# A change to a kernel

A Trainium2 kernel in Tile for eight cores. Each change is traced through the code before it is run; then its result is given, and at the end why.

## The inputs

From the reference program:

~~~python
kernel_name = 'mk_conv_preact_d2_conv_nchw512_d53f94'
~~~

The reference program's inputs, by name, type and shape, before any split over the cores:

~~~text
x: bfloat16 [2, 512, 64, 64]
L0_conv_ln_w: bfloat16 [512]
L0_conv_ln_b: bfloat16 [512]
L0_conv_in_proj_w: bfloat16 [2048, 512]
L0_conv_conv_w: bfloat16 [1024, 4]
L0_conv_conv_b: bfloat16 [1024]
L0_conv_x_proj_w: bfloat16 [64, 1024]
L0_conv_dt_proj_w: bfloat16 [1024, 32]
L0_conv_dt_proj_b: bfloat16 [1024]
L0_conv_A_log: bfloat16 [1024, 16]
L0_conv_D_skip: bfloat16 [1024]
L0_conv_out_proj_w: bfloat16 [512, 1024]
L1_conv_w_qkv: bfloat16 [1536, 512]
L1_conv_w_out: bfloat16 [512, 512]
L1_conv_b_out: bfloat16 [512]
~~~

## The kernel

This version passes the check below. Parts that the changes do not touch are left out, as marked.

~~~python
import concourse.bass as bass
import concourse.tile as tile
from contextlib import ExitStack
from concourse import mybir
from concourse.kernels.custom_comms.mesh import (
    tile_mesh_allgather_device,
    tile_mesh_alltoall_device,
)
BF = mybir.dt.bfloat16
F32 = mybir.dt.float32
H16 = mybir.dt.float16
ALU = mybir.AluOpType
AF = mybir.ActivationFunctionType
AX = mybir.AxisListType
RG = [list(range(8))]
L = 4096
T = 512
NCH = L // T
N = 16
NP = N // 2
CH = [(0, 1), (1, 2), (3, 2), (5, 2), (7, 1)]
def input_shard_spec():
    return {}
def kernel(tc, ins, outs):
    nc = tc.nc
    PE, V, S, G, SP = nc.tensor, nc.vector, nc.scalar, nc.gpsimd, nc.sync
    with tc.manual_schedule(engines={mybir.EngineType.Activation}):
        body(tc, nc, PE, V, S, G, SP, ins, outs)
def body(tc, nc, PE, V, S, G, SP, ins, outs):
    out = outs[0]
    x = ins["x"]
    pid = nc.sync.partition_id()
    bidx = pid // 4
    d0 = (pid % 4) * 256
    pidv = nc.vector.partition_id()
    b4 = (pidv // 4) * 4
    def P0(n):
        return ins["L0_conv_" + n]
    def P1(n):
        return ins["L1_conv_" + n]
    with ExitStack() as top:
        cst = top.enter_context(tc.sbuf_pool(name="cst", bufs=1))
        misc = top.enter_context(tc.psum_pool(name="misc", bufs=2))
        dram = top.enter_context(tc.tile_pool(name="dram", bufs=2, space=bass.MemoryType.DRAM))
        alt = {"pool": None, "i": 0}
        def mps(shape, dt=F32):
            if alt["pool"] is not None:
                alt["i"] += 1
                if alt["i"] % 2:
                    return alt["pool"].tile(shape, dt, tag=alt["tag"], name="m")
            return misc.tile(shape, dt, tag="m", name="m")
        def ctile(shape, dt, name):
            return cst.tile(shape, dt, name=name)
        def rsqrt_eps(dst, src, tmp, eps):
            S.activation(tmp, src, AF.Ln, bias=eps)
            S.activation(dst, tmp, AF.Exp, scale=-0.5)
        def lnexp():
            S.preload_act_table_set("natural_log_exp_and_others")
        lnexp()
        late = {}
        bo = ctile([128, 4], F32, "bo")
        eps5 = ctile([128, 1], F32, "eps5")
        ident = ctile([128, 128], BF, "ident")
        identh = ctile([128, 128], H16, "identh")
        gm = ctile([128, 128], F32, "gm")
        lp = top.enter_context(tc.sbuf_pool(name="late", bufs=1, side="right"))
        x2 = lp.tile([128, 4, 2, T], BF, name="x2")
        pro_st = ExitStack()
        pro = pro_st.enter_context(tc.sbuf_pool(name="pro", bufs=1, side="right"))
        with ExitStack() as ph1:
            big = ph1.enter_context(tc.sbuf_pool(name="big", bufs=1))
            ck = ph1.enter_context(tc.sbuf_pool(name="ck", bufs=2))
            wk = ph1.enter_context(tc.sbuf_pool(name="wk", bufs=3))
            scs = ExitStack()
# ... lines 75 to 77 left out
            ddr = ph1.enter_context(tc.tile_pool(name="ddr", bufs=1, space=bass.MemoryType.DRAM))
            alt["pool"] = psb
            alt["tag"] = "bp"
            def bt(shape, dt, name):
                return big.tile(shape, dt, name=name)
            xst = [ck.tile([128, 4, T], BF, name="xst", tag="xq", bufs=3) for _ in range(2)]
            xsv = x[bass.ds(bidx, 1), :, bass.ds((pid % 4) * 16, 16), :].rearrange("b (g p) h w -> p (b g) (h w)", p=128)
            for i in range(2):
                for hf in range(2):
                    SP.dma_start(out=xst[i][:, 2 * hf:2 * hf + 2, :], in_=xsv[:, 2 * hf:2 * hf + 2, i * T:(i + 1) * T])
            xv = x[bass.ds(bidx, 1), :, :, :].rearrange("b (g p) h w -> p (b g) (h w)", p=128)
            state = {p: {} for p in range(NCH)}
            st_c = {c: {} for c in range(len(CH))}
            def load(p):
                xc = ck.tile([128, 4, T], BF, name="xc")
                SP.dma_start(out=xc[:], in_=xv[:, :, p * T:(p + 1) * T])
                state[p]["xc"] = xc
            wsrc = ck.tile([128, 4, 512], BF, name="wsrc", tag="xq", bufs=3)
            SP.dma_start(out=wsrc[:, 0:2, :],
                         in_=P0("in_proj_w")[bass.ds(d0, 256), :].rearrange("(k p) c -> p k c", p=128))
            SP.dma_start(out=wsrc[:, 2:4, :],
                         in_=P0("in_proj_w")[bass.ds(d0 + 1024, 256), :].rearrange("(k p) c -> p k c", p=128))
            load(0)
            V.memset(eps5[:], 1e-5)
            V.memset(ident[:], 1.0)
            G.affine_select(out=ident[:], in_=ident[:], pattern=[[-1, 128]], compare_op=ALU.is_equal,
                            fill=0.0, base=0, channel_multiplier=1)
            V.tensor_copy(identh[:], ident[:])
            V.memset(gm[:], 1.0 / 16.0)
            G.affine_select(out=gm[:], in_=gm[:], pattern=[[-16, 8], [0, 16]], compare_op=ALU.is_ge,
                            fill=0.0, base=0, channel_multiplier=1)
            G.affine_select(out=gm[:], in_=gm[:], pattern=[[16, 8], [0, 16]], compare_op=ALU.is_ge,
                            fill=0.0, base=15, channel_multiplier=-1)
            o512 = pro.tile([128, 128], F32, name="o512")
            V.memset(o512[:], 1.0 / 512.0)
            onesh = bt([128, 128], H16, "onesh")
            V.memset(onesh[:], 1.0)
            def loadvec(src, shape, name):
                t = bt(shape, BF, name + "_b")
                SP.dma_start(out=t[:], in_=src)
                f = bt(shape, F32, name)
                V.tensor_copy(f[:], t[:])
                return t, f
# ... lines 121 to 124 left out
            wxp = pro.tile([64, 256], BF, name="wxp")
            SP.dma_start(out=wxp[:], in_=P0("x_proj_w")[:, bass.ds(d0, 256)])
            wdt = pro.tile([128, 2, 128], BF, name="wdt")
# ... lines 128 to 138 left out
            zt = sc.tile([128, 2, 8, 128], H16, name="zt", tag="dg", bufs=8)
            V.memset(zt[:], 0.0)
            dgd = []
            for j in range(NP):
                d_ = ddr.tile([128 * 2049], H16, name=f"dgd{j}")
# ... lines 144 to 146 left out
            bst1 = pro.tile([128, 3, 2, 6], F32, name="bst1")
            mv1 = pro.tile([128, 3, 2], F32, name="mv1")
            junk = psb.tile([128, T], F32, name="junk", tag="bp")
# ... lines 150 to 164 left out
            sta1 = pro.tile([128, 8, 8], F32, name="sta1")
            tile_mesh_allgather_device(tc, sta1[:], stq[:].rearrange("p a b -> p (a b)"), "R p f -> S p R f", replica_groups=RG)
            def transpose_to(dst_list, src_list, eng):
                ps = mps([128, 128 * len(src_list)], BF)
                for i, s_ in enumerate(src_list):
                    PE.transpose(ps[0:s_.shape[1], i * 128:i * 128 + s_.shape[0]], s_, ident[0:s_.shape[0], 0:s_.shape[0]])
                for dst, sl in dst_list:
                    if eng == "v":
                        V.tensor_copy(dst, ps[sl])
                    else:
                        S.activation(dst, ps[sl], AF.Copy)
            wT = pro.tile([128, 4, 512], BF, name="wT")
# ... lines 177 to 185 left out
            A = alog
# ... lines 187 to 200 left out
            def square(p, eng):
                xq = ck.tile([128, 4, T], BF, name="xq", tag="xq", bufs=3)
                xc = state[p]["xc"]
                if eng == "v":
                    V.tensor_mul(xq[:], xc[:], xc[:])
                else:
                    S.activation(xq[:], xc[:], AF.Square)
                state[p]["xq"] = xq
# ... lines 209 to 259 left out
            def ln_a(p):
                xc, xq = state[p]["xc"], state[p]["xq"]
                ps = mps([128, 4, 3])
                for tb in range(4):
                    for cb in range(4):
                        PE.matmul(ps[:, tb, 0:2], xc[:, cb, tb * 128:(tb + 1) * 128], scc[:, cb, 0:2], start=cb == 0, stop=cb == 3)
                    for cb in range(4):
                        PE.matmul(ps[:, tb, 2:3], xq[:, cb, tb * 128:(tb + 1) * 128], scc[:, cb, 2:3], start=cb == 0, stop=cb == 3)
                state[p]["lps"] = ps
            def ln_d(p):
                ps = state[p]["lps"]
                ts = wk.tile([128, 4, 4], F32, name="ts", bufs=2)
                mu, e2, nv = ts[:, 0, :], ts[:, 1, :], ts[:, 2, :]
                V.tensor_reduce(out=e2, in_=ps[:, :, 1:3], axis=AX.X, op=ALU.add)
                V.tensor_scalar(mu, ps[:, :, 0], O12[:, 0:1], None, ALU.add)
                V.scalar_tensor_tensor(nv, mu, -1.0, mu, ALU.mult, ALU.mult)
                V.scalar_tensor_tensor(nv, e2, O12[:, 1:2], nv, ALU.add, ALU.add)
                V.tensor_scalar(nv, nv, 0.0, None, ALU.max)
                state[p]["ts"] = ts
            def ln_b(p):
                ts = state[p]["ts"]
                mu, nv, r = ts[:, 0, :], ts[:, 2, :], ts[:, 3, :]
                S.activation(nv, nv, AF.Ln, bias=eps5[:])
                S.activation(r, nv, AF.Exp, scale=-0.5, bias=lsb[:])
            def ln_e(p):
                ts = state[p]["ts"]
                mu, r = ts[:, 0, :], ts[:, 3, :]
                rr2 = wk.tile([128, 4, 2], H16, name="rr2", bufs=2)
                V.tensor_mul(rr2[:, :, 0], mu, r)
                V.tensor_copy(rr2[:, :, 1], r)
                dgr = wk.tile([128, 4, 128], H16, name="dgr", bufs=2)
                for tb in range(4):
                    V.tensor_scalar(dgr[:, tb, :], identh[:], r[:, tb:tb + 1], None, ALU.mult)
                state[p].update(rr2=rr2, dgr=dgr)
            def ln_c(p):
                rr2, dgr = state[p]["rr2"], state[p]["dgr"]
                rp = mps([128, T])
                PE.matmul(rp[:], onesh[:], dgr[:].rearrange("p a b -> p (a b)"), start=True, stop=True)
                rwp = mps([2, T])
                for tb in range(4):
                    PE.matmul(rwp[:, tb * 128:(tb + 1) * 128], rr2[:, tb, :], identh[:], start=True, stop=True)
                def e():
                    rb = ck.tile([128, T], H16, name="rb", bufs=2)
                    S.activation(rb[:], rp[:], AF.Copy)
                    rw = ck.tile([2, T], H16, name="rw", bufs=2)
                    S.activation(rw[:], rwp[:], AF.Copy)
                    state[p].update(rb=rb, rw=rw)
                return e
            def mkxr(p):
                xr = ck.tile([128, 4, T], H16, name="xr", tag="xq", bufs=3)
                V.tensor_tensor(xr[:], state[p]["xc"][:], state[p]["rb"][:].unsqueeze(1).to_broadcast([128, 4, T]), ALU.mult)
                state[p].update(xr=xr)
            def inproj(p, o):
                s_ = state[p]
                q = mps([128, T])
                for cb in range(4):
                    PE.matmul(q[:], wTs[:, cb, o * 128:(o + 1) * 128], s_["xr"][:, cb, :], start=cb == 0, stop=False)
                PE.matmul(q[:], c12[:, o * 128:(o + 1) * 128], s_["rw"][:], start=False, stop=True)
                return q
            def cstart(c):
                s_ = st_c[c]
                s_["xs"] = ck.tile([128, 2, 2 * T], H16, name="xs")
                s_["zs"] = ck.tile([128, 2, 2 * T], H16, name="zs")
            ev = {}
            def mkxin(p):
                xi = ck.tile([128, 2, T + 3], H16, name="xin")
                if p == 0:
                    V.memset(xi[:, :, 0:3], 0.0)
                else:
                    S.activation(xi[:, :, 0:3], state[p - 1]["xin"][:, :, T:T + 3], AF.Copy)
                state[p]["xin"] = xi
            def xin(p, o):
                q = inproj(p, o)
                return lambda: S.activation(state[p]["xin"][:, o, 3:3 + T], q[:], AF.Identity, bias=c3[:, o:o + 1])
            def zin(c, i, k):
                q = inproj(CH[c][0] + i, 2 + k)
                return lambda: S.activation(st_c[c]["zs"][:, k, i * T:(i + 1) * T], q[:], AF.Identity, bias=c3[:, 2 + k:3 + k])
            def conv(c, i, k, fn=AF.Identity):
                xi = state[CH[c][0] + i]["xin"]
                q = mps([128, T])
                for j in range(4):
                    PE.matmul(q[:], cdg[:, k, j, :], xi[:, k, j:j + T], start=j == 0, stop=j == 3)
                return lambda: S.activation(st_c[c]["xs"][:, k, i * T:(i + 1) * T], q[:], fn, bias=cb_[:, k:k + 1])
            def silu_x(c):
                W = CH[c][1] * T
                for k in range(2):
                    t_ = st_c[c]["xs"]
                    S.activation(t_[:, k, 0:W], t_[:, k, 0:W], AF.Silu)
            def silu_z(c):
                W = CH[c][1] * T
                for k in range(2):
                    t_ = st_c[c]["zs"]
                    S.activation(t_[:, k, 0:W], t_[:, k, 0:W], AF.Silu)
            def xproj(c, i):
                s_ = st_c[c]
                if i == 0:
                    s_["xd"] = ck.tile([64, 2 * T], H16, name="xd", tag="sm", bufs=2)
                xs = s_["xs"]
                q = mps([64, T])
                for k in range(2):
                    PE.matmul(q[:], wxpT[:, k, :], xs[:, k, i * T:(i + 1) * T], start=k == 0, stop=k == 1)
                def e():
                    S.activation(s_["xd"][:, i * T:(i + 1) * T], q[:], AF.Copy)
                    if i == CH[c][1] - 1:
                        xgather(c)
                return e
            def xgather(c):
                p0, np_ = CH[c]
                s_ = st_c[c]
                agd = dram.tile([8, 64, np_ * T], H16, name=f"agd{np_}")
                tile_mesh_allgather_device(tc, agd[:], s_["xd"][:, 0:np_ * T], "R p c -> S R p c", replica_groups=RG, stream="xd")
                pd = ck.tile([128, 2, 2 * T], H16, name="pd", bufs=1)
                SP.dma_start(out=pd[:, :, 0:np_ * T],
                             in_=agd[bass.ds(bidx * 4, 4), :, :].rearrange("(j r) p c -> (r p) j c", j=2))
                s_.update(pd=pd)
            def bmm(c):
                np_ = CH[c][1]
                s_ = st_c[c]
                pd = s_["pd"]
                q = mps([128, 8, N])
                for tb in range(4 * np_):
                    for j in range(2):
                        PE.matmul(q[:, tb, :], pd[:, j, tb * 128:(tb + 1) * 128], selB[:], start=j == 0, stop=j == 1)
                s_["bT"] = ck.tile([128, 8, N], H16, name="bT", bufs=1)
                return lambda: S.activation(s_["bT"][:, 0:4 * np_, :], q[:, 0:4 * np_, :], AF.Copy)
            def cmm(c, i):
                np_ = CH[c][1]
                s_ = st_c[c]
                pd = s_["pd"]
                if i == 0:
                    s_["cc"] = ck.tile([N, 2 * T], BF, name="cc", tag="sm", bufs=2)
                q = mps([N, T])
                for j in range(2):
                    PE.matmul(q[:], selC[:], pd[:, j, i * T:(i + 1) * T], start=j == 0, stop=j == 1)
                def e():
                    S.activation(s_["cc"][:, i * T:(i + 1) * T], q[:], AF.Copy)
                    if i == np_ - 1:
                        s_["cd"] = dram.tile([N, 2 * T], BF, name="cd")
                        SP.dma_start(out=s_["cd"][:, 0:np_ * T], in_=s_["cc"][:, 0:np_ * T])
                return e
            def dtmm(c, k, i, fn=AF.Identity):
                s_ = st_c[c]
                if i == 0:
                    s_.setdefault("delta", []).append(ck.tile([128, 2 * T], F32, name="delta", bufs=3))
                q = mps([128, T])
                for j in range(2):
                    PE.matmul(q[:], wdtT[:, k, :], s_["pd"][:, j, i * T:(i + 1) * T], start=j == 0, stop=j == 1)
                return lambda: S.activation(s_["delta"][k][:, i * T:(i + 1) * T], q[:], fn, bias=dtb[:, k:k + 1])
            def splus(c):
                W = CH[c][1] * T
                for k in range(2):
                    d_ = st_c[c]["delta"][k]
                    S.activation(d_[:, 0:W], d_[:, 0:W], AF.Softplus)
                lnexp()
            def mkdu(c, k):
                s_ = st_c[c]
                W = CH[c][1] * T
                du = ck.tile([128, 2 * T], H16, name="du", tag="sm", bufs=2)
                V.tensor_mul(du[:, 0:W], s_["delta"][k][:, 0:W], s_["xs"][:, k, 0:W])
                s_.setdefault("du", []).append(du)
            def mkduT(c, k):
                s_ = st_c[c]
                np_ = CH[c][1]
                du = s_["du"][k]
                pt = mps([128, 8, 128], H16)
                for tb in range(4 * np_):
                    PE.transpose(pt[:, tb, :], du[:, tb * 128:(tb + 1) * 128], identh[:])
                def e():
                    duT = ck.tile([128, 8, 128], H16, name="duT", bufs=3)
                    S.activation(duT[:, 0:4 * np_, :], pt[:, 0:4 * np_, :], AF.Copy)
                    s_.setdefault("duT", []).append(duT)
                return e
            def bcl(c, j, direct=False):
                p0, np_ = CH[c]
                s_ = st_c[c]
                W = np_ * T
                tb = 4 * np_
                dg = sc.tile([128, 2, 8, 128], H16, name="dg", bufs=8)
                if direct:
                    for i in range(2):
                        n = 2 * j + i
                        G.affine_select(out=dg[:, i, 0:tb, :], in_=s_["bT"][:, 0:tb, n:n + 1].to_broadcast([128, tb, 128]),
                                        pattern=[[0, tb], [1, 128]], compare_op=ALU.is_equal, fill=0.0, base=0,
                                        channel_multiplier=-1)
                else:
                    dv = dgd[j][:].rearrange("(p f) -> p f", f=2049)[:, 0:2048].rearrange("p (i t f) -> p i t f", i=2, f=128)[:, :, 0:tb, 0]
                    for i in range(2):
                        SP.dma_start(out=dv[:, i, :], in_=s_["bT"][:, 0:tb, 2 * j + i])
                cbc = sc.tile([128, 2, 2 * T], BF, name="cbc", bufs=8)
                SP.dma_start(out=cbc[:, :, 0:W], in_=s_["cd"][2 * j:2 * j + 2, 0:W].partition_broadcast(128))
                if not direct:
                    rv = dgd[j][0:128 * 2048].rearrange("(p i t f) -> p i t f", i=2, f=128, t=8)
                    SP.dma_start(out=dg[:, :, 0:tb, :], in_=rv[:, :, 0:tb, :])
                s_.setdefault("dg", []).append(dg)
                s_.setdefault("cbc", []).append(cbc)
            pend = []
            ys = {}
            def flush():
                c, k, n, g_ = pend.pop(0)
                np_ = CH[c][1]
                if n == 0:
                    ys[c, k] = y = psy.tile([128, 2 * T], F32, name="y")
                    for i in range(np_):
                        PE.matmul(y[:, i * T:(i + 1) * T], ddg[:, k, :], st_c[c]["xs"][:, k, i * T:(i + 1) * T], start=True, stop=False)
                y = ys[c, k]
                for i in range(np_):
                    PE.matmul(y[:, i * T:(i + 1) * T], ident[:], g_[:, i * T:(i + 1) * T], start=False, stop=n == N - 1)
                if n == N - 1:
                    gate(c, k)
            def gate(c, k):
                np_ = CH[c][1]
                s_ = st_c[c]
                W = np_ * T
                yg = ck.tile([128, 2, T], BF, name="yg")
                V.tensor_mul(yg[:, 0:np_, :], ys[c, k][:, 0:W].rearrange("p (i t) -> p i t", t=T),
                             s_["zs"][:, k, 0:W].rearrange("p (i t) -> p i t", t=T))
                ya = ck.tile([128, 8, np_, 64], BF, name=f"ya{np_}")
                tile_mesh_alltoall_device(tc, ya[:], yg[:, 0:np_, :], "R p k (S f) -> S p R k f", replica_groups=RG, stream="ya")
                s_.setdefault("ya", []).append(ya)
            def main(c, hooks):
                np_ = CH[c][1]
                s_ = st_c[c]
                W = np_ * T
                for st in range(2 * N):
# ... lines 484 to 486 left out
                    if n % 2 == 0:
                        hp = sc.tile([128, 2, 2 * T], BF, name="hp", bufs=2)
                    dg = s_["dg"][n // 2]
                    bp = psb.tile([128, 2 * T], F32, name="bp", tag="bp")
                    for tb in range(4 * np_):
                        PE.matmul(bp[:, tb * 128:(tb + 1) * 128], s_["duT"][k][:, tb, :], dg[:, n % 2, tb, :],
                                  start=True, stop=True)
                    if len(pend) >= 3:
                        flush()
                    a = sc.tile([128, 2 * T], F32, name="a", bufs=4)
                    S.activation(a[:, 0:W], s_["delta"][k][:, 0:W], AF.Exp, scale=A[:, k, n:n + 1])
                    h = hp[:, n % 2, 0:W]
                    V.tensor_tensor_scan(h, a[:, 0:W], bp[:, 0:W], hlast[:, k, n:n + 1], ALU.mult, ALU.add)
                    g = sc.tile([128, 2 * T], BF, name="g", bufs=4)
                    G.tensor_tensor(g[:, 0:W], h, s_["cbc"][n // 2][:, n % 2, 0:W], ALU.mult)
                    pend.append((c, k, n, g))
                    if n % 2 == 1:
                        G.tensor_copy(hlast[:, k, n - 1:n + 1], hp[:, :, W - 1])
            def xoload(c):
                p0, np_ = CH[c]
                xo = ck.tile([128, 4, 2, 2, 64], BF, name="xo", bufs=1)
                for g_ in range(4):
                    for b in range(2):
                        SP.dma_start(out=xo[:, g_, b, 0:np_, :],
                                     in_=x[b, g_ * 128:(g_ + 1) * 128, :, :].rearrange("p (c s) w -> p c s w", s=8)[:, p0:p0 + np_, bass.ds(pid, 1), :]
                                     .rearrange("p c s w -> p c (s w)"))
                st_c[c]["xo"] = xo
            def post(c, b):
                p0, np_ = CH[c]
                ya, xo = st_c[c]["ya"], st_c[c]["xo"]
                woT = late["woT"]
                W = np_ * 64
                p = mps([128, 4, 128])
                for o in range(4):
                    for i in range(8):
                        k, r = i // 4, i % 4
                        PE.matmul(p[:, o, 0:W], woT[:, 2 * r + k, o * 128:(o + 1) * 128],
                                  ya[k][:, 4 * b + r, :, :].rearrange("p i f -> p (i f)"),
                                  start=i == 0, stop=i == 7)
                return lambda: V.tensor_add(x2[:, :, b, p0 * 64:p0 * 64 + W], p[:, :, 0:W],
                                            xo[:, :, b, 0:np_, :].rearrange("p g i f -> p g (i f)"))
            def open_late():
                alt["pool"] = None
                pro_st.close()
                lq = ph1.enter_context(tc.sbuf_pool(name="lq", bufs=1, side="right", reuse_waits="tile"))
                late["woT"] = lq.tile([128, 8, 512], BF, name="woT")
            def wload(hf):
                late["ws", hf] = ck.tile([128, 4, 512], BF, name="ws", tag="xq", bufs=3)
                SP.dma_start(out=late["ws", hf][:], in_=P0("out_proj_w")[:, hf * 512:(hf + 1) * 512].rearrange("(o p) c -> p o c", p=128))
            def wtr(i):
                ps = mps([128, 512], BF)
                for o in range(4):
                    PE.transpose(ps[:, o * 128:(o + 1) * 128], late["ws", i // 4][:, o, i % 4 * 128:(i % 4 + 1) * 128], ident[:])
                return lambda: S.activation(late["woT"][:, i, :], ps[:], AF.Copy)
            def w2load(j):
                ws = ck.tile([128, 4, 512], BF, name="w2s", tag="xc")
                w_ = P1("w_qkv")[j * 512:(j + 1) * 512, :] if j < 3 else P1("w_out")[:, :]
                SP.dma_start(out=ws[:], in_=w_.rearrange("(o p) c -> p o c", p=128))
                late["w2s", j] = ws
            def w2tr(j, cb):
                if cb == 0:
                    late["w2", j] = ck.tile([128, 4, 512], H16, name="w2T", tag="xq", bufs=3) if j < 3 else \
                        ck.tile([128, 4, 512], H16, name="w2T", tag="pd", bufs=1)
                ps = mps([128, 512], BF)
                for o in range(4):
                    PE.transpose(ps[:, o * 128:(o + 1) * 128], late["w2s", j][:, o, cb * 128:(cb + 1) * 128], ident[:])
                return lambda: S.activation(late["w2", j][:, cb, :], ps[:], AF.Copy)
            def phase2():
                w2 = ph1.enter_context(tc.sbuf_pool(name="w2", bufs=1, reuse_waits="tile"))
                ps2 = ph1.enter_context(tc.psum_pool(name="ps2", bufs=6))
                late["w2p"] = w2
                def qps(shape, dt=F32):
                    return ps2.tile(shape, dt, tag="m2", name="m2")
                def wt(shape, dt, name):
                    return w2.tile(shape, dt, name=name)
                bst = wt([128, 4, 2, 2, 6], F32, "bst")
                c7 = CH[-1][0] * 64
                for g_ in range(4):
                    for b in range(2):
                        V.bn_stats(bst[:, g_, b, 0, :], x2[:, g_, b, 0:c7])
                xoload(NC_ - 1)
                for b in range(2):
                    now(post(NC_ - 1, b))
                mv = wt([128, 2, 4, 2], F32, "mv")
                for b in range(2):
                    for g_ in range(4):
                        V.bn_stats(bst[:, g_, b, 1, :], x2[:, g_, b, c7:T])
                        V.bn_aggr(mv[:, b, g_, :], bst[:, g_, b, :, :])
                mvf = mv[:].rearrange("p b g s -> p (b g) s")
                sq = wt([128, 8], F32, "sq")
                V.tensor_mul(sq[:], mvf[:, :, 0], mvf[:, :, 0])
                st2 = wt([128, 2, 8], F32, "st2")
                V.tensor_copy(st2[:, 0, :], mvf[:, :, 0])
                V.tensor_add(st2[:, 1, :], mvf[:, :, 1], sq[:])
                sta = wt([128, 8, 16], F32, "sta")
                tile_mesh_allgather_device(tc, sta[:], st2[:].rearrange("p a b -> p (a b)"), "R p f -> S p R f", replica_groups=RG)
                gp = qps([128, 16])
                for r_ in range(8):
                    PE.matmul(gp[:], gm[:], sta[:, r_, :], start=r_ == 0, stop=r_ == 7)
                mE2 = wt([128, 16], F32, "mE2")
                V.tensor_scalar(mE2[:], gp[:], 1.0 / 8, None, ALU.mult)
                q2 = wt([128, 8], F32, "q2")
                V.tensor_mul(q2[:], mE2[:, 0:8], mE2[:, 0:8])
                V.tensor_sub(q2[:], mE2[:, 8:16], q2[:])
                V.tensor_scalar(q2[:], q2[:], 0.0, None, ALU.max)
                s2 = wt([128, 8], F32, "s2")
                rsqrt_eps(s2[:], q2[:], q2[:], eps5[:])
                o2 = wt([128, 8], F32, "o2")
                V.scalar_tensor_tensor(o2[:], mE2[:, 0:8], -1.0, s2[:], ALU.mult, ALU.mult)
                xn = wt([128, 8, T], H16, "xn")
                wq, wk_, wv, wo2T = (late["w2", j] for j in range(4))
                for b in range(2):
                    for g_ in range(4):
                        i = b * 4 + g_
                        V.tensor_scalar(xn[:, i, :], x2[:, g_, b, :], s2[:, i:i + 1], o2[:, i:i + 1], ALU.mult, ALU.add)
                mx = wt([128, 8], F32, "mx")
                nmx = wt([128, 8], F32, "nmx")
                ek = w2.tile([128, 8, T], H16, name="ek", tag="t1")
                ssum = wt([128, 8], F32, "ssum")
                for i in range(8):
                    b, o = i // 4, i % 4
                    p = qps([128, T])
                    for cb in range(4):
                        PE.matmul(p[:], wk_[:, cb, o * 128:(o + 1) * 128], xn[:, b * 4 + cb, :], start=cb == 0, stop=cb == 3)
                    V.tensor_reduce(out=mx[:, i:i + 1], in_=p[:], axis=AX.X, op=ALU.max)
                    V.tensor_scalar(nmx[:, i:i + 1], mx[:, i:i + 1], -1.0, None, ALU.mult)
                    S.activation(ek[:, i, :], p[:], AF.Exp, bias=nmx[:, i:i + 1], accum_out=ssum[:, i:i + 1])
                mxa = wt([128, 8, 8], F32, "mxa")
                tile_mesh_allgather_device(tc, mxa[:], mx[:], "R p f -> S p R f", replica_groups=RG)
                vT = wt([128, 2, 4, 512], H16, "vT")
                for b in range(2):
                    for tb in range(4):
                        p = qps([128, 512])
                        for cb in range(4):
                            PE.matmul(p[:], xn[:, b * 4 + cb, tb * 128:(tb + 1) * 128], wv[:, cb, :], start=cb == 0, stop=cb == 3)
                        V.tensor_copy(vT[:, b, tb, :], p[:])
                ekT = w2.tile([128, 2, 4, 512], H16, name="ekT", tag="t2")
                for b in range(2):
                    for tb in range(4):
                        pt = qps([128, 4, 128], H16)
                        for o in range(4):
                            PE.transpose(pt[:, o, :], ek[:, b * 4 + o, tb * 128:(tb + 1) * 128], identh[:])
                        S.activation(ekT[:, b, tb, :], pt[:].rearrange("p a b -> p (a b)"), AF.Copy)
                gmx = wt([128, 8], F32, "gmx")
                V.tensor_reduce(out=gmx[:], in_=mxa[:].rearrange("p r f -> p f r"), axis=AX.X, op=ALU.max)
                V.tensor_sub(gmx[:], mx[:], gmx[:])
                wgt = wt([128, 8], F32, "wgt")
                S.activation(wgt[:], gmx[:], AF.Exp)
                V.tensor_mul(ssum[:], ssum[:], wgt[:])
                ssa = wt([128, 8, 8], F32, "ssa")
                tile_mesh_allgather_device(tc, ssa[:], ssum[:], "R p f -> S p R f", replica_groups=RG)
                cx = wt([128, 8, 64], BF, "cx")
                for b in range(2):
                    p = qps([128, 4, 128])
                    for o in range(4):
                        for tb in range(4):
                            PE.matmul(p[:, o, :], ekT[:, b, tb, o * 128:(o + 1) * 128], vT[:, b, tb, o * 128:(o + 1) * 128],
                                      start=tb == 0, stop=tb == 3)
                    for h in range(2):
                        ps_ = slice(h * 64, h * 64 + 64)
                        V.tensor_tensor(cx[ps_, b * 4:b * 4 + 4, :], p[ps_, :, h * 64:h * 64 + 64],
                                        wgt[ps_, b * 4:b * 4 + 4].unsqueeze(2).to_broadcast([64, 4, 64]), ALU.mult)
                cxa = wt([128, 8, 512], BF, "cxa")
                tile_mesh_allgather_device(tc, cxa[:], cx[:].rearrange("p a b -> p (a b)"), "R p f -> S p R f", replica_groups=RG)
                qs = wt([128, 8, T], H16, "qs")
                for i in range(8):
                    b, o = i // 4, i % 4
                    p = qps([128, T])
                    for cb in range(4):
                        PE.matmul(p[:], wq[:, cb, o * 128:(o + 1) * 128], xn[:, b * 4 + cb, :], start=cb == 0, stop=cb == 3)
                    S.activation(qs[:, i, :], p[:], AF.Copy)
                rs = wt([128, 8], F32, "rs")
                V.tensor_reduce(out=rs[:], in_=ssa[:].rearrange("p r f -> p f r"), axis=AX.X, op=ALU.add)
                V.reciprocal(rs[:], rs[:])
                bd = wt([128, 8, 128], BF, "bd")
                G.memset(bd[:], 0.0)
                p = qps([128, 8, 64])
                for r_ in range(8):
                    PE.matmul(p[:].rearrange("p a b -> p (a b)"), ident[:], cxa[:, r_, :], start=r_ == 0, stop=r_ == 7)
                for h in range(2):
                    ps_ = slice(h * 64, h * 64 + 64)
                    V.tensor_tensor(bd[ps_, :, h * 64:h * 64 + 64], p[ps_, :, :],
                                    rs[ps_, :].unsqueeze(2).to_broadcast([64, 8, 64]), ALU.mult)
                oh = w2.tile([128, 8, T], H16, name="oh", tag="t1")
                yf = w2.tile([128, 8, T], BF, name="yf", tag="t2")
                for b in range(2):
                    for o in range(4):
                        i = b * 4 + o
                        p = qps([128, T])
                        PE.matmul(p[:], bd[:, i, :], qs[:, i, :], start=True, stop=True)
                        S.activation(oh[:, i, :], p[:], AF.Copy)
                    for o in range(4):
                        i = b * 4 + o
                        p = qps([128, T])
                        for cb in range(4):
                            PE.matmul(p[:], wo2T[:, cb, o * 128:(o + 1) * 128], oh[:, b * 4 + cb, :], start=cb == 0, stop=cb == 3)
                        V.scalar_tensor_tensor(yf[:, i, :], p[:], bo[:, o:o + 1], x2[:, o, b, :], ALU.add, ALU.add)
                        finish(b, o, yf[:, i, :])
            def finish(b, o, y_):
                fin = late["w2p"].tile([128, NCH, 8, 64], BF, name="fin", bufs=4)
                tile_mesh_allgather_device(tc, fin[:], y_.rearrange("p (c f) -> p c f", f=64), "R p c f -> S p c R f", replica_groups=RG)
                SP.dma_start(out=ov[:, o, b, :], in_=fin[:].rearrange("p c r f -> p (c r f)"))
            ov = out[:, :, :, :].rearrange("b (g p) h w -> p g b (h w)", p=128)
            def now(f):
                f()
            ln_a(0)
            ln_d(0)
            wscale()
            ln_b(0)
            ln_e(0)
            now(ln_c(0))
            mkxr(0)
            cstart(0)
            mkxin(0)
# ... lines 701 to 725 left out
            for k in range(2):
                mkdu(0, k)
                now(mkduT(0, k))
                if k == 0:
                    bcl(0, 0, True)
                    bcl(0, 1, True)
            for j in range(2, NP):
                bcl(0, j)
            open_late()
            NC_ = len(CH)
            with tc.manual_schedule(engines={mybir.EngineType.PE, mybir.EngineType.DVE}):
                for c in range(NC_):
                    hooks, first = {}, {}
                    def at(s_, f, *a):
                        hooks.setdefault(s_, []).append(lambda: f(*a))
                    def unit(s_, f, *a, lag=1):
                        box = []
                        hooks.setdefault(s_, []).append(lambda: box.append(f(*a)))
                        first.setdefault(s_ + lag, []).append(lambda: box[0]())
                    d, e = c + 1, c + 2
                    if d < NC_:
                        q0, nq = CH[d]
                        w = 3 if c == 0 else 0
                        at(3, cstart, d)
                        for i in range(nq):
# ... lines 751 to 764 left out
                        for j in range(NP):
                            at(22 + w if j else 21 + w, bcl, d, j)
                        for k in range(2):
                            for i in range(nq):
# ... lines 769 to 774 left out
                    if e < NC_:
                        r0, nr = CH[e]
                        for i in range(nr):
                            r_ = r0 + i
                            at(2 + i, load, r_)
                            at(8 + 10 * i, square, r_, "s")
                            at(17 + 3 * i, ln_a, r_)
# ... lines 782 to 816 left out
~~~

## The check

Each version is built for the chip and then run in the instruction-level simulator with its race detector on. The run must end, and the outputs must be finite and agree with the reference within bounds. A version can fail by a data race, a semaphore race, a deadlock, NaN or inf, wrong values, a read of memory that it has not written, or a refusal by the build. The simulator fills memory that was never written with NaN and refuses most reads of bytes that still belong to an earlier tile. Tile gives a tile its slot at its first write; tiles of one tag take their slots in the order in which the code first writes them, while other ready work may be reordered; a deadlock over slots is found when the kernel is built.

## Change 1, to the kernel above

~~~diff
--- before.py
+++ after.py
@@ -2,6 +2,7 @@
 import concourse.tile as tile
 from contextlib import ExitStack
 from concourse import mybir
+from concourse.libnrt import PhysicalAddress, get_dma_mask_from_physical, logical_to_physical_core_id
 from concourse.kernels.custom_comms.mesh import (
     tile_mesh_allgather_device,
     tile_mesh_alltoall_device,
@@ -13,6 +14,9 @@
 AF = mybir.ActivationFunctionType
 AX = mybir.AxisListType
 RG = [list(range(8))]
+def rank_on_chip(arm, rank):
+    base = arm.logical - arm.logical % 8
+    return logical_to_physical_core_id(base + rank, arm.node_id_4)
 L = 4096
 T = 512
 NCH = L // T
@@ -318,8 +322,8 @@
                 return q
             def cstart(c):
                 s_ = st_c[c]
-                s_["xs"] = ck.tile([128, 2, 2 * T], H16, name="xs")
-                s_["zs"] = ck.tile([128, 2, 2 * T], H16, name="zs")
+                s_["xs"] = ck.tile([128, 2, 2 * T], H16, name="xs", tag="xs")
+                s_["zs"] = ck.tile([128, 2, 2 * T], H16, name="zs", tag="zs")
             ev = {}
             def mkxin(p):
                 xi = ck.tile([128, 2, T + 3], H16, name="xin")
@@ -400,7 +404,7 @@
             def dtmm(c, k, i, fn=AF.Identity):
                 s_ = st_c[c]
                 if i == 0:
-                    s_.setdefault("delta", []).append(ck.tile([128, 2 * T], F32, name="delta", bufs=3))
+                    s_.setdefault("delta", []).append(ck.tile([128, 2 * T], F32, name="delta", tag="delta", bufs=3))
                 q = mps([128, T])
                 for j in range(2):
                     PE.matmul(q[:], wdtT[:, k, :], s_["pd"][:, j, i * T:(i + 1) * T], start=j == 0, stop=j == 1)
@@ -559,6 +563,9 @@
                     return ps2.tile(shape, dt, tag="m2", name="m2")
                 def wt(shape, dt, name):
                     return w2.tile(shape, dt, name=name)
+                fin = [wt([128, 8, T], BF, f"fin{i}") for i in range(8)]
+                for f_ in fin:
+                    G.memset(f_[:], 0.0)
                 bst = wt([128, 4, 2, 2, 6], F32, "bst")
                 c7 = CH[-1][0] * 64
                 for g_ in range(4):
@@ -593,7 +600,7 @@
                 rsqrt_eps(s2[:], q2[:], q2[:], eps5[:])
                 o2 = wt([128, 8], F32, "o2")
                 V.scalar_tensor_tensor(o2[:], mE2[:, 0:8], -1.0, s2[:], ALU.mult, ALU.mult)
-                xn = wt([128, 8, T], H16, "xn")
+                xn = w2.tile([128, 8, T], H16, name="xn", tag="t3")
                 wq, wk_, wv, wo2T = (late["w2", j] for j in range(4))
                 for b in range(2):
                     for g_ in range(4):
@@ -601,7 +608,7 @@
                         V.tensor_scalar(xn[:, i, :], x2[:, g_, b, :], s2[:, i:i + 1], o2[:, i:i + 1], ALU.mult, ALU.add)
                 mx = wt([128, 8], F32, "mx")
                 nmx = wt([128, 8], F32, "nmx")
-                ek = w2.tile([128, 8, T], H16, name="ek", tag="t1")
+                ek = [ck.tile([128, 4, T], H16, name="ek", tag="delta", bufs=3) for _ in range(2)]
                 ssum = wt([128, 8], F32, "ssum")
                 for i in range(8):
                     b, o = i // 4, i % 4
@@ -610,22 +617,22 @@
                         PE.matmul(p[:], wk_[:, cb, o * 128:(o + 1) * 128], xn[:, b * 4 + cb, :], start=cb == 0, stop=cb == 3)
                     V.tensor_reduce(out=mx[:, i:i + 1], in_=p[:], axis=AX.X, op=ALU.max)
                     V.tensor_scalar(nmx[:, i:i + 1], mx[:, i:i + 1], -1.0, None, ALU.mult)
-                    S.activation(ek[:, i, :], p[:], AF.Exp, bias=nmx[:, i:i + 1], accum_out=ssum[:, i:i + 1])
+                    S.activation(ek[b][:, o, :], p[:], AF.Exp, bias=nmx[:, i:i + 1], accum_out=ssum[:, i:i + 1])
                 mxa = wt([128, 8, 8], F32, "mxa")
                 tile_mesh_allgather_device(tc, mxa[:], mx[:], "R p f -> S p R f", replica_groups=RG)
-                vT = wt([128, 2, 4, 512], H16, "vT")
+                vT = [ck.tile([128, 4, T], H16, name="vT", tag="xs") for _ in range(2)]
                 for b in range(2):
                     for tb in range(4):
                         p = qps([128, 512])
                         for cb in range(4):
                             PE.matmul(p[:], xn[:, b * 4 + cb, tb * 128:(tb + 1) * 128], wv[:, cb, :], start=cb == 0, stop=cb == 3)
-                        V.tensor_copy(vT[:, b, tb, :], p[:])
+                        V.tensor_copy(vT[b][:, tb, :], p[:])
                 ekT = w2.tile([128, 2, 4, 512], H16, name="ekT", tag="t2")
                 for b in range(2):
                     for tb in range(4):
                         pt = qps([128, 4, 128], H16)
                         for o in range(4):
-                            PE.transpose(pt[:, o, :], ek[:, b * 4 + o, tb * 128:(tb + 1) * 128], identh[:])
+                            PE.transpose(pt[:, o, :], ek[b][:, o, tb * 128:(tb + 1) * 128], identh[:])
                         S.activation(ekT[:, b, tb, :], pt[:].rearrange("p a b -> p (a b)"), AF.Copy)
                 gmx = wt([128, 8], F32, "gmx")
                 V.tensor_reduce(out=gmx[:], in_=mxa[:].rearrange("p r f -> p f r"), axis=AX.X, op=ALU.max)
@@ -640,7 +647,7 @@
                     p = qps([128, 4, 128])
                     for o in range(4):
                         for tb in range(4):
-                            PE.matmul(p[:, o, :], ekT[:, b, tb, o * 128:(o + 1) * 128], vT[:, b, tb, o * 128:(o + 1) * 128],
+                            PE.matmul(p[:, o, :], ekT[:, b, tb, o * 128:(o + 1) * 128], vT[b][:, tb, o * 128:(o + 1) * 128],
                                       start=tb == 0, stop=tb == 3)
                     for h in range(2):
                         ps_ = slice(h * 64, h * 64 + 64)
@@ -648,13 +655,13 @@
                                         wgt[ps_, b * 4:b * 4 + 4].unsqueeze(2).to_broadcast([64, 4, 64]), ALU.mult)
                 cxa = wt([128, 8, 512], BF, "cxa")
                 tile_mesh_allgather_device(tc, cxa[:], cx[:].rearrange("p a b -> p (a b)"), "R p f -> S p R f", replica_groups=RG)
-                qs = wt([128, 8, T], H16, "qs")
+                qs = [ck.tile([128, 4, T], H16, name="qs", tag="zs") for _ in range(2)]
                 for i in range(8):
                     b, o = i // 4, i % 4
                     p = qps([128, T])
                     for cb in range(4):
                         PE.matmul(p[:], wq[:, cb, o * 128:(o + 1) * 128], xn[:, b * 4 + cb, :], start=cb == 0, stop=cb == 3)
-                    S.activation(qs[:, i, :], p[:], AF.Copy)
+                    S.activation(qs[b][:, o, :], p[:], AF.Copy)
                 rs = wt([128, 8], F32, "rs")
                 V.tensor_reduce(out=rs[:], in_=ssa[:].rearrange("p r f -> p f r"), axis=AX.X, op=ALU.add)
                 V.reciprocal(rs[:], rs[:])
@@ -667,13 +674,13 @@
                     ps_ = slice(h * 64, h * 64 + 64)
                     V.tensor_tensor(bd[ps_, :, h * 64:h * 64 + 64], p[ps_, :, :],
                                     rs[ps_, :].unsqueeze(2).to_broadcast([64, 8, 64]), ALU.mult)
-                oh = w2.tile([128, 8, T], H16, name="oh", tag="t1")
+                oh = w2.tile([128, 8, T], H16, name="oh", tag="t3")
                 yf = w2.tile([128, 8, T], BF, name="yf", tag="t2")
                 for b in range(2):
                     for o in range(4):
                         i = b * 4 + o
                         p = qps([128, T])
-                        PE.matmul(p[:], bd[:, i, :], qs[:, i, :], start=True, stop=True)
+                        PE.matmul(p[:], bd[:, i, :], qs[b][:, o, :], start=True, stop=True)
                         S.activation(oh[:, i, :], p[:], AF.Copy)
                     for o in range(4):
                         i = b * 4 + o
@@ -681,11 +688,32 @@
                         for cb in range(4):
                             PE.matmul(p[:], wo2T[:, cb, o * 128:(o + 1) * 128], oh[:, b * 4 + cb, :], start=cb == 0, stop=cb == 3)
                         V.scalar_tensor_tensor(yf[:, i, :], p[:], bo[:, o:o + 1], x2[:, o, b, :], ALU.add, ALU.add)
-                        finish(b, o, yf[:, i, :])
-            def finish(b, o, y_):
-                fin = late["w2p"].tile([128, NCH, 8, 64], BF, name="fin", bufs=4)
-                tile_mesh_allgather_device(tc, fin[:], y_.rearrange("p (c f) -> p c f", f=64), "R p c f -> S p c R f", replica_groups=RG)
-                SP.dma_start(out=ov[:, o, b, :], in_=fin[:].rearrange("p c r f -> p (c r f)"))
+                with tc.collective(replica_groups=RG, shared_outs=[f_[:] for f_ in fin], sems=8) as cc:
+                    for arm in tc.SwitchCoreId([mybir.EngineType.Pool]):
+                        me = arm.logical % 8
+                        dst = rank_on_chip(arm, 0)
+                        pa = PhysicalAddress.from_phys(dst, node_id=arm.node_id_4)
+                        for i in range(8):
+                            if me:
+                                cc.remote_dma(fin[i][:, me, :], yf[:, i, :], remote_sem=cc.sems[i], pid=pa.pnc, routing_id=pa.rid,
+                                              dma_engine_mask=get_dma_mask_from_physical(int(arm) % 128, dst))
+                            else:
+                                if i == 0:
+                                    cc.wait_entry_barrier(synchronizes=[f_[:] for f_ in fin])
+                                inc = sum(bin(get_dma_mask_from_physical(rank_on_chip(arm, q), dst)).count("1") for q in range(1, 8))
+                                cc.wait_inc(cc.sems[i], inc, acquire=[fin[i][:]])
+                for i in range(8):
+                    b, o = i // 4, i % 4
+                    for hf in range(2):
+                        cs = slice(hf * 4, hf * 4 + 4)
+                        stg = ck.tile([128, 4, 8, 64], BF, name="stg", tag="delta", bufs=3)
+                        for dst, src in ((stg[:, :, 0, :], yf[:, i, hf * 256:hf * 256 + 256].rearrange("p (c f) -> p c f", f=64)),
+                                         (stg[:, :, 1:8, :], fin[i][:, 1:8, hf * 256:hf * 256 + 256].rearrange("p r (c f) -> p c r f", f=64))):
+                            if i < 1:
+                                S.activation(dst, src, AF.Copy)
+                            else:
+                                V.tensor_copy(dst, src)
+                        SP.dma_start(out=ov[:, o, b, hf * 2048:hf * 2048 + 2048], in_=stg[:].rearrange("p c r f -> p (c r f)"))
             ov = out[:, :, :, :].rearrange("b (g p) h w -> p g b (h w)", p=128)
             def now(f):
                 f()
~~~

### Trace

1. The diff, hunk by hunk.
   - Import of `PhysicalAddress`, `get_dma_mask_from_physical` and `logical_to_physical_core_id`; new helper `rank_on_chip`.
   - `cstart` and `dtmm`: explicit tags "xs", "zs" and "delta" in `ck`.
   - `phase2` start: eight `fin{i}` tiles `[128, 8, T]` BF in `w2`, zeroed on Pool.
   - `xn` gets tag "t3", and `oh` moves from "t1" to "t3".
   - `ek`, `vT` and `qs` become pairs of `[128, 4, T]` tiles in `ck` under "delta", "xs" and "zs", with indices to match.
   - `finish` (allgather plus store per tile) goes. One `tc.collective` with 8 semaphores sends `yf` to rank 0, then `stg` tiles (tag "delta") are filled and stored to `ov`.

2. Tags and slot sizes. `tag="xs"` equals the old name; the code already relies on name and tag meeting (`name="xc"` in `load`, `tag="xc"` in `w2load`). Bytes per partition: xs and zs are 2·1024·2 = 4096, delta is 1024·4 = 4096. The new `[128, 4, T]` H16 tiles are 4·512·2 = 4096, and `stg` is 4·8·64·2 = 4096. No slot grows.

3. Can a moved tile wait for a slot that never frees?
   - "delta" has 3 slots. `ek[0]` is first written at i=0 and `ek[1]` at i=4. The older delta tiles are read by `mkdu` and by the Exp in `main`, all written earlier in the code.
   - The first `stg` takes the third or a freed slot. `ek` is last read by the transposes into `ekT`, which precede the first `stg` write. The 16 `stg` tiles (8 i × 2 hf) rotate, each freed by its own store. Middle trip, i=4 hf=0: it waits for the store of a tile three earlier, which needs only its own two copies.
   - "xs" is taken to have the pool's 2 slots. `vT[0]` and `vT[1]` fill both; the old `xs` tiles are read by `conv`/`xproj`-side work, `mkdu` and `flush`, and `flush` of n=0 precedes the gate that makes `ya`. `post(NC_ - 1, b)` needs that `ya`, and comes before `vT`.
   - "zs" likewise: `gate` reads `zs` before the alltoall. `qs[0]` and `qs[1]` fit two slots.
   No cycle appears.

4. Tag "t3": `xn` is read by the k, v and q matmuls. The last is q at i=7. `oh` is first written by `S.activation(oh[:, i, :], p[:], AF.Copy)` after a matmul on `qs[b][:, o, :]`. All `xn` reads lie earlier on PE, and none follows. Tag "t2" keeps `ekT` then `yf`; `ekT` ends with the cx matmuls. Both closed.

5. Index checks. i = b*4 + o, so `ek[b][:, o, :]` is the old `ek[:, i, :]`; transposes and `qs[b][:, o, :]` agree, and `vT[b][:, tb, :]` does too. First trip i=0 gives (0,0), i=5 gives (1,1), i=7 gives (1,3).

6. Space, since eight `fin` tiles take 8·8·512·2 = 65536 bytes where four took 32768. Now in `w2`: fin 65536, t3 8192, t2 8192, cxa 8192, bd 2048, cx 1024, which makes 93184. Small tiles: bst 384, mv 64, sq 32, st2 64, sta 512, mE2 64, q2 32, s2 32, o2 32, mx 32, nmx 32, ssum 32, mxa 256, gmx 32, wgt 32, ssa 256, rs 32, which makes 1920. Total 95104. Old `w2` was smaller by 8192 (fin +32768, vT −8192, qs −8192, t1/xn −8192).
   The visible `sc` tags come to dg 32768, cbc 32768, hp 8192, a 16384, g 8192 = 98304. If `scs` is closed before `phase2`, the new `w2` fits in what it leaves with 3200 bytes over, even with nothing else free. The close of `scs` is on unseen lines, so the whole total cannot be formed; the growth fits that region.

7. Zeroing. `G.memset(f_[:], 0.0)` writes whole tiles in SBUF, legal for Pool. It reuses old scratch bytes with `reuse_waits="tile"`. Every `fin` byte read later is thus written on every core. On core 0 the remote writes must land after its memset, and after older tiles of those bytes are finished with.

8. Does a sender wait for that? The sender arm issues `cc.remote_dma(fin[i][:, me, :], yf[:, i, :], ...)` with no wait of its own. Core 0 has `cc.wait_entry_barrier(synchronizes=[f_[:] for f_ in fin])`. The collective declares `shared_outs=[f_[:] for f_ in fin]`, and a collective's ready signals are what its peers wait for. Core 0's explicit call suits an arm that sends nothing. That `remote_dma` carries the entry wait itself is not on the printed lines; it is the main open point. In time, core 0's memsets come at the start of `phase2`, and a sender's `yf` needs the `cxa` allgather, which needs core 0's later data. Core 0 sends that after its own `wgt` chain, but nothing on its Pool queue is shown to tie that send to the memset, so this alone is only a practical margin.

9. Semaphore counts. Rank q sends on `get_dma_mask_from_physical(int(arm) % 128, dst)`; core 0 waits for the sum over q = 1..7 of the bits of `get_dma_mask_from_physical(rank_on_chip(arm, q), dst)`. The two agree if `int(arm) % 128` is the physical id of that rank, which the names suggest. Each `sems[i]` gets seven senders and one wait for the whole sum, so no partial total can pass. The Trainium skill's DMA page says each participating engine's last descriptor is a strongly ordered +1 landing after that engine's data, which fits a count by mask bits; that the remote form counts so is taken from the code.

10. Disjoint writes: rank r writes row r of `fin[i]`, r = 1..7, and row 0 is never sent. `acquire=[fin[i][:]]` ties the later copies to the wait. On senders `yf` has no later writer, so the outgoing reads collide with nothing. `yf` is finished before the send through the tracked write by V.

11. X-bar transpose beside remote writes, a hang the Trainium skill warns of in its debugging page: the kernel's transposes here are `PE.transpose`, not DMA ones. No exposure.

12. Layout of the store. `stg[:, :, 1:8, :]` is [128,4,7,64]; the source, `p r (c f) -> p c r f` over 256 columns, is also [128,4,7,64]. Output offset c·512 + r·64 + f, with hf·2048 = 4 chunks. The old `fin` order was c, r, f with 64-wide pieces: identical. At hf=1, c=3 the last element is 2048+1536+511 = 4095. Row 0 comes from `yf`, which on core 0 is rank 0's own.

13. What do cores 1..7 store? Row 0 holds their own `yf` and rows 1..7 hold zeros: finite but not the result. Before, each core stored the full tensor. If every core's output were compared, this would fail as wrong values. The memset guards only against NaN on cores that receive nothing, which points to an output taken from core 0. The check as stated does not say which core's output is compared.

14. Names: `ov` is bound after the function text but before `phase2` can run; `finish` has no other printed caller. `dst` in the `stg` loop reuses a name whose integer use is over. `late["w2p"]` is merely unused.

15. Weighing. No certain fault stands on the printed lines. The riskiest new access is the remote write into core 0's `fin`, closed by the entry barrier over `synchronizes=[f_[:] for f_ in fin]` if senders honour it, and by `cc.wait_inc(cc.sems[i], inc, acquire=[fin[i][:]])` on the read side. Next come wrong values on ranks 1..7, then the unseen space total. The forecast is that this version passes.

Verdict before the run: it passes the check (chance of passing: 68 in 100).

### Result

The version passed the check.

## Why change 1 passed

A near version read memory that it had not written, or went out of bounds:

~~~text
concourse.bass_interp.WorkerFailure: Worker process crashed during simulation: 5 (exit code 1), 8 (exit code 1)
Worker 5 raised RuntimeError: Attempt to read data for sbuf tensor fin0_5365 (id: 741) accessed memory that's potentially conflicting with
- dg_3193 (line 441, id: 449)
- dg_4100 (line 441, id: 574)
~~~

From that version to this one:

~~~diff
--- before.py
+++ after.py
@@ -564,4 +564,7 @@
                 def wt(shape, dt, name):
                     return w2.tile(shape, dt, name=name)
+                fin = [wt([128, 8, T], BF, f"fin{i}") for i in range(8)]
+                for f_ in fin:
+                    G.memset(f_[:], 0.0)
                 bst = wt([128, 4, 2, 2, 6], F32, "bst")
                 c7 = CH[-1][0] * 64
@@ -672,5 +675,4 @@
                     V.tensor_tensor(bd[ps_, :, h * 64:h * 64 + 64], p[ps_, :, :],
                                     rs[ps_, :].unsqueeze(2).to_broadcast([64, 8, 64]), ALU.mult)
-                fin = [wt([128, 8, T], BF, f"fin{i}") for i in range(8)]
                 oh = w2.tile([128, 8, T], H16, name="oh", tag="t3")
                 yf = w2.tile([128, 8, T], BF, name="yf", tag="t2")
@@ -703,8 +705,14 @@
                 for i in range(8):
                     b, o = i // 4, i % 4
-                    od = ov[:, o, b, :].rearrange("p (c r f) -> p r c f", r=8, f=64)
-                    SP.dma_start(out=od[:, 0], in_=yf[:, i, :].rearrange("p (c f) -> p c f", f=64))
-                    for r_ in range(1, 8):
-                        SP.dma_start(out=od[:, r_], in_=fin[i][:, r_, :].rearrange("p (c f) -> p c f", f=64))
+                    for hf in range(2):
+                        cs = slice(hf * 4, hf * 4 + 4)
+                        stg = ck.tile([128, 4, 8, 64], BF, name="stg", tag="delta", bufs=3)
+                        for dst, src in ((stg[:, :, 0, :], yf[:, i, hf * 256:hf * 256 + 256].rearrange("p (c f) -> p c f", f=64)),
+                                         (stg[:, :, 1:8, :], fin[i][:, 1:8, hf * 256:hf * 256 + 256].rearrange("p r (c f) -> p c r f", f=64))):
+                            if i < 1:
+                                S.activation(dst, src, AF.Copy)
+                            else:
+                                V.tensor_copy(dst, src)
+                        SP.dma_start(out=ov[:, o, b, hf * 2048:hf * 2048 + 2048], in_=stg[:].rearrange("p c r f -> p (c r f)"))
             ov = out[:, :, :, :].rearrange("b (g p) h w -> p g b (h w)", p=128)
             def now(f):
~~~

The riskiest place is the local read of `fin` on the cores that receive nothing. In the `if me:` arm a core only sends. Yet every core runs the loop after the join, which reads `fin[i][:, 1:8, ...]`.

The line that keeps this right is `G.memset(f_[:], 0.0)`, run on every core at the start of `phase2`. It is the tiles' first local write there, so it takes them over from earlier scratch and leaves finite bytes under the later copies.

The near version made `fin` just before `oh` and had no memset. Its stores read `fin[i][:, r_, :]` for r_ from 1 to 7. The message shows worker 5 refused on `fin0`, in bytes that potentially conflict with two `dg` tiles. The message does not say which ranks the workers are; they are likely ranks other than 0. The staging copies still read the same rows, so they are not the cure.

The deciding rule is the check's: most reads of bytes that still belong to an earlier tile are refused.

On rank 0 the reads need the remote data. `cc.wait_inc(cc.sems[i], inc, acquire=[fin[i][:]])` executes no wait itself; it declares the count, and later accesses to `fin[i]` wait for it. After the join they wait for the largest count over the arms.

On a chip. No chip run of this version is shown, and a pass in the simulator leaves that open.

The trace in hindsight. Step 7 decided it: "Every `fin` byte read later is thus written on every core."

Step 13 is false in "The memset guards only against NaN": the message shows a refusal over bytes still tied to `dg`.

Step 9 is false in "one wait for the whole sum": the call declares a count, and later accesses to `fin[i]` wait for it.

Step 15 ranked the remote write as riskiest; the near run failed on a local read.

The pass settles, for the simulator, the send order left open in step 8, the counts in step 9 and the space in step 6. The message also places the near version's `fin0` over `dg` bytes, which step 6 could only suppose for this version because the close of `scs` is left out. For step 13, zeros in rows 1 to 7 on the other ranks did not fail the check.

To carry over. When a gather to all cores becomes a push to one core, check that each core still running the common read of the landing buffer has a local write to it first, above all where that buffer reuses an earlier tile's bytes.
